# A change to a kernel

A Trainium2 kernel in Tile for eight cores. Each change is traced through the code before it is run; then its result is given, and at the end why.

## The inputs

From the reference program:

~~~python
kernel_name = 'mk_early_fusion_d1_tok_img1024_r4_94a5b7'
~~~

The reference program's inputs, by name, type and shape, before any split over the cores:

~~~text
x: bfloat16 [64, 3, 96, 96]
txt: bfloat16 [64, 77, 256]
L0_tok_W: bfloat16 [256, 768]
L0_tok_b: bfloat16 [256]
L0_tok_cls_token: bfloat16 [1, 1, 256]
L0_tok_pos_enc: bfloat16 [1, 37, 256]
L0_attn_Wq: bfloat16 [256, 256]
L0_attn_bq: bfloat16 [256]
L0_attn_Wk: bfloat16 [256, 256]
L0_attn_bk: bfloat16 [256]
L0_attn_Wv: bfloat16 [256, 256]
L0_attn_bv: bfloat16 [256]
L0_attn_Wo: bfloat16 [256, 256]
L0_attn_bo: bfloat16 [256]
L0_ffn_gate_w: bfloat16 [8, 256]
L0_ffn_w_gate: bfloat16 [8, 128, 256]
L0_ffn_w_up: bfloat16 [8, 128, 256]
L0_ffn_w_down: bfloat16 [8, 256, 128]
~~~

## The kernel

This version passes the check below.

~~~python
from concourse import bass, mybir
from concourse.libnrt import (
    PhysicalAddress,
    get_dma_mask_from_physical,
    logical_to_physical_core_id,
)
BF = mybir.dt.bfloat16
F32 = mybir.dt.float32
ACT = mybir.ActivationFunctionType
OP = mybir.AluOpType
AX = mybir.AxisListType
ENG = mybir.EngineType
NB = 8
T = 114
GB = 4
GT = GB * T
PT = 2 * T
EPS = 1e-5
EVEN = [(0, 114, 0)]
ODD = [(64, 114, 0), (0, 64, 50)]
PIECES = [(0, 2), (2, 2), (4, 1), (5, 1), (6, 1), (7, 1)]
def input_shard_spec():
    cores = ("core_a", "core_b", "hbm")
    return {
        "x": (cores, None, None, None),
        "txt": (cores, None, None),
        "L0_ffn_w_gate": (cores, None, None),
        "L0_ffn_w_up": (cores, None, None),
        "L0_ffn_w_down": (cores, None, None),
    }
def engines(src, dst):
    mask = get_dma_mask_from_physical(src, dst)
    while bin(mask).count("1") > 8:
        mask &= mask - 1
    return mask
def phys_of(arm, rank):
    return logical_to_physical_core_id(
        arm.logical - arm.logical % 8 + rank, arm.node_id_4, trn_type="TRN2"
    )
ORDER = [
    3, 2, 1, 0, 12, 24, 16, 13, 23, 11, 15, 18, 17, 14, 21, 20, 19, 22, 27, 29, 28, 34, 30, 35, 38,
    36, 32, 37, 31, 33, 40, 39, 5, 9, 41, 10, 4, 7, 8, 42, 136, 43, 6, 74, 137, 25, 44, 26, 138,
    139, 45, 46, 47, 141, 51, 75, 59, 48, 57, 76, 142, 140, 49, 60, 50, 145, 55, 143, 58, 79, 198,
    144, 56, 52, 61, 77, 146, 147, 260, 200, 78, 80, 62, 199, 81, 203, 83, 63, 149, 201, 262, 53,
    150, 82, 261, 70, 54, 204, 202, 265, 151, 64, 71, 84, 263, 65, 152, 266, 153, 264, 72, 156, 85,
    73, 154, 66, 207, 157, 269, 67, 267, 155, 158, 87, 86, 205, 68, 206, 159, 88, 162, 69, 89, 161,
    209, 160, 210, 90, 208, 163, 91, 94, 148, 268, 92, 211, 96, 164, 93, 212, 272, 271, 95, 165,
    213, 166, 270, 97, 167, 214, 215, 99, 168, 98, 100, 169, 216, 218, 217, 170, 219, 171, 220, 101,
    273, 221, 180, 172, 102, 274, 222, 173, 181, 275, 174, 178, 103, 175, 182, 104, 179, 176, 276,
    223, 277, 177, 183, 224, 105, 280, 184, 225, 106, 282, 107, 189, 279, 226, 190, 281, 108, 191,
    227, 192, 283, 185, 109, 228, 193, 186, 194, 229, 118, 196, 110, 230, 119, 197, 111, 112, 116,
    120, 113, 363, 231, 121, 285, 114, 117, 115, 122, 187, 232, 123, 364, 188, 195, 124, 284, 233,
    125, 127, 126, 346, 278, 133, 358, 236, 128, 347, 360, 129, 237, 130, 234, 241, 286, 131, 359,
    132, 348, 242, 287, 134, 351, 135, 349, 288, 352, 334, 243, 289, 244, 361, 327, 335, 245, 329,
    235, 246, 240, 290, 238, 322, 328, 247, 239, 291, 339, 323, 248, 330, 341, 340, 292, 249, 251,
    362, 350, 324, 252, 293, 253, 250, 353, 257, 254, 325, 256, 294, 331, 255, 295, 354, 258, 326,
    296, 365, 259, 304, 298, 336, 305, 299, 355, 382, 366, 303, 332, 306, 297, 383, 307, 342, 300,
    302, 367, 308, 337, 375, 377, 309, 343, 333, 376, 387, 310, 338, 378, 389, 301, 388, 384, 311,
    312, 390, 319, 344, 385, 313, 356, 314, 345, 315, 418, 316, 318, 317, 368, 386, 379, 357, 320,
    369, 370, 391, 321, 372, 371, 406, 419, 373, 411, 407, 413, 374, 412, 394, 414, 396, 395, 408,
    397, 399, 409, 401, 400, 415, 398, 380, 410, 402, 392, 381, 403, 420, 404, 393, 421, 416, 405,
    422, 417, 423,
]
ENGINE = {
    31: "ACT", 32: "ACT", 33: "ACT", 35: "ACT", 36: "ACT", 39: "ACT", 45: "ACT", 46: "ACT",
    49: "ACT", 50: "ACT", 56: "DVE", 85: "POOL", 88: "DVE", 132: "DVE", 146: "POOL", 150: "DVE",
    194: "ACT", 208: "POOL", 209: "POOL", 255: "DVE", 256: "ACT", 270: "POOL", 271: "POOL",
    317: "ACT", 318: "DVE", 338: "DVE", 362: "DVE", 374: "DVE", 379: "DVE", 386: "DVE", 398: "DVE",
    403: "DVE", 410: "DVE",
}
class Graph:
    def __init__(self):
        self.ops = []
    def add(self, eng, dur, fn, deps=(), prio=0.0, take=None, give=None, use=None):
        if use is None:
            use = [(t, b) for t in (take, give) if t is not None for b in range(2)]
        deps = tuple(d for d in deps if d is not None)
        self.ops.append((eng, dur, fn, deps, prio, take, give, tuple(use)))
        return len(self.ops) - 1
    def issue(self):
        done, n = set(), len(self.ops)
        for i in ORDER or range(n):
            eng, _, fn, deps, _, _, _, _ = self.ops[i]
            assert done.issuperset(deps)
            done.add(i)
            if fn is None:
                continue
            if isinstance(eng, str):
                fn()
            else:
                fn(ENGINE.get(i, eng[0]))
        assert len(done) == n
def kernel(tc, ins, outs):
    nc = tc.nc
    x, txt = ins["x"], ins["txt"]
    W, bt, cls, pos = (ins["L0_tok_" + n] for n in ("W", "b", "cls_token", "pos_enc"))
    Wq, bq, Wk, bk, Wv, bv, Wo, bo = (
        ins["L0_attn_" + n] for n in ("Wq", "bq", "Wk", "bk", "Wv", "bv", "Wo", "bo")
    )
    gw, wg, wu, wd = (ins["L0_ffn_" + n] for n in ("gate_w", "w_gate", "w_up", "w_down"))
    out = outs[0]
    V, S, P, PE, SP = nc.vector, nc.scalar, nc.gpsimd, nc.tensor, nc.sync
    with (
        tc.sbuf_pool(name="cst", bufs=1) as cp,
        tc.sbuf_pool(name="work", bufs=2) as wp,
        tc.sbuf_pool(name="deep", bufs=4) as dp,
        tc.psum_pool(name="ps", bufs=2) as pp,
        tc.tile_pool(name="scratch", bufs=1, space=bass.MemoryType.DRAM) as rp,
    ):
        tiles = {}
        copy = {"ACT": S.copy, "DVE": V.tensor_copy}
        def bank():
            return pp.tile([128, 512], F32, name="F", bufs=4)
        def bank16():
            return pp.tile([128, 1024], BF, name="F", bufs=4)
        def banks2():
            return pp.tile([128, 2, 512], F32, name="Y", bufs=2)
        h2 = cp.tile([T, NB, 256], F32, name="h2")
        res = [cp.tile([T, c, 256], BF, name=f"res{n}") for n, (_, c) in enumerate(PIECES)]
        G = [cp.tile([T, 8, c, 256], BF, name=f"G{n}") for n, (_, c) in enumerate(PIECES)]
        mine = cp.tile([128, 768], BF, name="mine")
        every = cp.tile([128, 8, 768], BF, name="every")
        xsT = cp.tile([128, 2, NB, T], BF, name="xsT")
        xnat, xT = [], []
        h = cp.tile([T + 1, NB, 256], BF, name="h")
        Wn = [cp.tile([128, 768], BF, name=f"Wn{t}") for t in range(2)]
        for g in range(2):
            xnat.append(cp.tile([72, 16, 6, 16], BF, name=f"xnat{g}"))
            xT.append(cp.tile([128, 3, 2, GB, 64], BF, name=f"xT{g}"))
        def load_x(eng, g):
            eng.dma_start(
                out=xnat[g][:].rearrange("r p n q -> r (p n q)"),
                in_=x[g * GB : (g + 1) * GB]
                .rearrange("b c h w -> (b c h w)")
                .rearrange("(r f) -> r f", f=1536),
            )
        load_x(SP, 0)
        for t in range(2):
            S.dma_start(out=Wn[t][:], in_=W[t * 128 : (t + 1) * 128, :])
        ident = cp.tile([128, 128], BF, name="ident")
        P.memset(ident[:], 0.0)
        P.affine_select(
            out=ident[:], in_=ident[:], compare_op=OP.not_equal, fill=1.0, base=0,
            pattern=[[-1, 128]], channel_multiplier=1,
        )
        for g in range(2):
            P.memset(xT[g][:, :, :, :, 0:1], 0.0)
            P.memset(xT[g][:, :, :, :, 37:64], 0.0)
        pb = cp.tile([97, 256], BF, name="pb")
        V.memset(pb[32:64, :], 0.0)
        V.memset(pb[64:97, :], 0.0)
        P.dma_start(out=pb[0:37, :], in_=pos[0])
        P.dma_start(out=pb[64:65, :], in_=cls[0])
        P.dma_start(out=pb[96:97, :], in_=bt[:].unsqueeze(0))
        he = h[:].rearrange("t (g two) d -> t two g d", two=2)
        te = txt.rearrange("(g two) t d -> two t g d", two=2)
        SP.dma_start(out=he[37:114, 0], in_=te[0])
        SP.dma_start(out=he[0:64, 1], in_=te[1, 13:77])
        SP.dma_start(out=he[101:114, 1], in_=te[1, 0:13])
        load_x(SP, 1)
        zer = cp.tile([128, 512], BF, name="zer")
        V.memset(zer[:], 0.0)
        bk1 = cp.tile([128, 256], BF, name="bk1")
        V.memset(bk1[:], 0.0)
        V.memset(bk1[0:1, :], 1.0)
        bqn = cp.tile([128, 2], BF, name="bqn")
        bvb = cp.tile([T, 256], BF, name="bvb")
        wqn = cp.tile([128, 4, 2, 256], BF, name="wqn")
        def load_w(i, w):
            SP.dma_start(out=wqn[:, i], in_=w.rearrange("(t p) f -> p t f", p=128))
        load_w(1, Wk)
        load_w(2, Wv)
        SP.dma_start(out=bk1[1:2, :], in_=bk[:].unsqueeze(0))
        load_w(0, Wq)
        SP.dma_start(out=bvb[:], in_=bv[:].partition_broadcast(T))
        SP.dma_start(out=bqn[:], in_=bq.rearrange("(j p) -> p j", p=128))
        load_w(3, Wo)
        gwn = cp.tile([8, 256], BF, name="gwn")
        fn = cp.tile([128, 3, 256], BF, name="fn")
        bor = cp.tile([128, 2], BF, name="bor")
        SP.dma_start(out=gwn[:], in_=gw[:])
        SP.dma_start(out=bor[:], in_=bo.rearrange("(j p) -> p j", p=128))
        SP.dma_start(out=fn[:, 0, :], in_=wg[0])
        SP.dma_start(out=fn[:, 1, :], in_=wu[0])
        SP.dma_start(
            out=fn[:, 2, :].rearrange("p (t i) -> p t i", t=2),
            in_=wd[0].rearrange("(t p) i -> p t i", p=128),
        )
        SP.dma_start(out=h[T : T + 1], in_=bo[:].partition_broadcast(NB).unsqueeze(0))
        warm = cp.tile([128, 1], F32, name="warm")
        S.activation(out=warm[:], in_=zer[:, 0:1], func=ACT.Exp)
        sel = cp.tile([97, 2, 64], BF, name="sel")
        P.memset(sel[:], 0.0)
        P.affine_select(
            out=sel[:], in_=sel[:], compare_op=OP.not_equal, fill=1.0, base=0,
            pattern=[[0, 2], [-1, 64]], channel_multiplier=1,
        )
        P.memset(sel[64:65, :, 0:1], 1.0)
        P.memset(sel[96:97, :, 1:37], 1.0)
        ones = cp.tile([128, PT], BF, name="ones")
        V.memset(ones[:], 1.0)
        mhalf = cp.tile([128, 2], F32, name="mhalf")
        V.memset(mhalf[:], -0.5)
        neg1 = cp.tile([128, 1], F32, name="neg1")
        V.memset(neg1[:], -1.0)
        WpT = cp.tile([128, 6, 256], BF, name="WpT")
        wT = cp.tile([128, 2, 3, 256], BF, name="wT")
        woT = cp.tile([128, 2, 272], BF, name="woT")
        def mm(n, cols):
            return n * max(cols, 110) * 0.000525
        def on_act(cols):
            return 0.05 + cols * 0.00084
        def on_dve(cols):
            return 0.07 + cols * 0.00105
        gr = Graph()
        add = gr.add
        def load(t):
            return add("DMA", t, None)
        vxs = [cp.tile([T, 2, 16, 17], BF, name=f"vx{i}") for i in range(4)]
        hm = cp.tile([128, 8], BF, name="hm")
        kvm = cp.tile([128, 2, 8, 17], BF, name="kvm")
        idx = cp.tile([T + 1, T], BF, name="idx")
        iot = cp.tile([128, 8], F32, name="iot")
        def heads():
            P.memset(hm[:], 1.0)
            P.affine_select(
                out=hm[:], in_=hm[:], compare_op=OP.is_ge, fill=0.0, base=0,
                pattern=[[-16, 8]], channel_multiplier=1,
            )
            P.affine_select(
                out=hm[:], in_=hm[:], compare_op=OP.is_ge, fill=0.0, base=15,
                pattern=[[16, 8]], channel_multiplier=-1,
            )
            for j in range(2):
                P.tensor_copy(kvm[:, j], hm[:].unsqueeze(2).to_broadcast([128, 8, 17]))
        def ident_ones():
            P.affine_select(
                out=idx[:], in_=ident[0 : T + 1, 0:T], compare_op=OP.is_ge, fill=1.0, base=T - 1,
                pattern=[[0, T]], channel_multiplier=-1,
            )
        def numbers():
            for e in range(8):
                P.memset(iot[:, e : e + 1], float(e))
        for e, t in (("POOL", 5.15), ("DVE", 1.9), ("ACT", 2.9), ("PE", 0.83)):
            add(e, t, None, [], -99)
        c_vx = [
            add("POOL", 0.14, lambda i=i: P.memset(vxs[i][:, :, :, 16:17], 1.0), [], 20 + i) for i in range(4)
        ]
        c_kvm = add("POOL", 0.9, heads, [], 21)
        c_idx = add("POOL", 0.23, ident_ones, [], 22)
        c_iot = add("POOL", 0.24, numbers, [], 23)
        d_x = [load(2.65), load(6.05)]
        d_w, d_pb = [load(3.3), load(4.35)], load(6.2)
        d_txt = [load(4.2), load(4.7)]
        d_q, d_k, d_v, d_o = load(7.2), load(6.4), load(6.8), load(8.2)
        d_bias, d_g, d_fn = load(7.2), load(8.25), load(10.2)
        bqs = cp.tile([128, 2, 2], F32, name="bqs")
        c_bq = [
            add("POOL", 0.15, lambda: P.tensor_scalar(
                out=bqs[:, 0], in0=bqn[:], scalar1=-1.0, scalar2=0.0, op0=OP.mult, op1=OP.add
            ), [d_bias]),
            add("POOL", 0.15, lambda: P.tensor_scalar(
                out=bqs[:, 1], in0=bqn[:], scalar1=1.0, scalar2=1.0, op0=OP.mult, op1=OP.add
            ), [d_bias]),
        ]
        def warm_up():
            t = bank()
            for i in range(5):
                PE.matmul(t[:], lhsT=zer[:, 0:128], rhs=zer[:], start=True, stop=True)
        o = add("PE", 3.0, warm_up, take=("F", "warm"), prio=-99)
        add("PE", 0.0, None, [o], give=("F", "warm"), prio=-99)
        o_xT = [[], []]
        def x_tokens(g, prio):
            xs = cp.tile([72, 6, 16, 16], BF, name=f"xperm{g}")
            def permute():
                V.tensor_copy(xs[:], xnat[g][:].rearrange("r p n q -> r n p q"))
            def transposes(ph, slot):
                def fn():
                    pt = tiles[slot] = bank16()
                    for nw in range(6):
                        PE.transpose(
                            pt[:, nw * 72 : (nw + 1) * 72],
                            xs[:, nw, ph * 8 : ph * 8 + 8, :].rearrange("r p q -> r (p q)"),
                            ident[0:72, 0:72],
                        )
                return fn
            def evac(ph, c, slot):
                def fn(e):
                    src = tiles[slot][:, 0:432].rearrange(
                        "f (nw b c nh) -> f c b nh nw", nw=6, b=GB, c=3
                    )
                    dst = xT[g][:, c, ph, :, 1:37].rearrange("f b (nh nw) -> f b nh nw", nw=6)
                    copy[e](dst, src[:, c])
                return fn
            a = add("DVE", 0.47, permute, [d_x[g]], prio)
            for ph in range(2):
                slot = ("F", f"x{g}{ph}")
                b = add("PE", 0.4, transposes(ph, slot), [a], prio, take=slot)
                for c in range(3):
                    o_xT[g].append(
                        add(("DVE", "ACT"), (0.215, 0.171), evac(ph, c, slot), [b], prio, give=slot)
                    )
        x_tokens(0, 0)
        o_W = []
        def patch_weights(t):
            slot = ("F", f"W{t}")
            def transposes():
                pt = tiles[slot] = bank16()
                for q in range(6):
                    PE.transpose(
                        pt[:, q * 128 : (q + 1) * 128], Wn[t][:, q * 128 : (q + 1) * 128], ident[:]
                    )
            def evac(e):
                copy[e](
                    WpT[:, :, t * 128 : (t + 1) * 128],
                    tiles[slot][:, 0:768].rearrange("p (q d) -> p q d", q=6),
                )
            a = add("PE", mm(6, 128), transposes, [d_w[t]], 0, take=slot)
            o_W.append(add(("DVE", "ACT"), (0.465, 0.691), evac, [a], 0, give=slot))
        patch_weights(0)
        patch_weights(1)
        x_tokens(1, 6)
        o_wT = {}
        def attn_weights(i, prio, dep, eng):
            slot = ("F", f"wT{i}")
            def transposes():
                pt = tiles[slot] = bank16()
                for k in range(2):
                    for t in range(2):
                        o = (k * 2 + t) * 128
                        PE.transpose(
                            pt[:, o : o + 128], wqn[:, i, t, k * 128 : (k + 1) * 128], ident[:]
                        )
            def evac(e):
                copy[e](
                    wT[:, :, i, :] if i < 3 else woT[:, :, 0:256],
                    tiles[slot][:, 0:512].rearrange("p (k o) -> p k o", k=2),
                )
            a = add("PE", mm(4, 128), transposes, [dep], prio, take=slot)
            o_wT[i] = add(("ACT", "DVE"), (0.478, 0.331), evac, [a], prio, give=slot)
        attn_weights(1, 0, d_k, "ACT")
        attn_weights(2, 0, d_v, "ACT")
        attn_weights(0, 0, d_q, "DVE")
        attn_weights(3, 0, d_o, "ACT")
        gT = cp.tile([128, 2, 16], BF, name="gT")
        cb = cp.tile([128, 8], F32, name="cb")
        gs = cp.tile([8, 6], F32, name="gs")
        gm = cp.tile([8, 2], F32, name="gm")
        gc = cp.tile([8, 256], F32, name="gc")
        gp = cp.tile([8, 512], BF, name="gp")
        bow = cp.tile([128, 2, T], BF, name="bow")
        def split(dst, src, n):
            V.tensor_copy(dst[..., 0:n], src)
            V.tensor_tensor(out=dst[..., n : 2 * n], in0=src, in1=dst[..., 0:n], op=OP.subtract)
        gate_rows = [
            ("POOL", 0.3, lambda: P.tensor_copy(bow[:], bor[:].unsqueeze(2).to_broadcast([128, 2, T]))),
            ("DVE", 0.335, lambda: V.bn_stats(out=gs[:], in_=gwn[:])),
            ("DVE", 0.075, lambda: V.bn_aggr(out=gm[:], in_=gs[:])),
            ("POOL", 0.15, lambda: P.tensor_scalar(
                out=gm[:, 1:2], in0=gm[:, 0:1], scalar1=-1.0, scalar2=0.0, op0=OP.mult, op1=OP.add
            )),
            ("POOL", 0.45, lambda: P.tensor_scalar(
                out=gc[:], in0=gwn[:], scalar1=gm[:, 1:2], scalar2=1.0, op0=OP.add, op1=OP.mult
            )),
            ("POOL", 0.35, lambda: P.tensor_copy(gp[:, 0:256], gc[:])),
            ("POOL", 0.62, lambda: P.tensor_tensor(
                out=gp[:, 256:512], in0=gc[:], in1=gp[:, 0:256], op=OP.subtract
            )),
        ]
        def gate_transposes():
            pt = tiles["gt"] = bank16()
            for hl in range(2):
                for k in range(2):
                    PE.transpose(
                        pt[:, k * 16 + hl * 8 : k * 16 + hl * 8 + 8],
                        gp[:, hl * 256 + k * 128 : hl * 256 + (k + 1) * 128], ident[0:8, 0:8],
                    )
        def gate_copy():
            V.tensor_copy(gT[:], tiles["gt"][:, 0:32].rearrange("p (k e) -> p k e", k=2))
        def gate_products():
            pg = tiles["gg"] = bank()
            for hh in range(2):
                for hl in range(2):
                    for k in range(2):
                        PE.matmul(
                            pg[:, hh * 8 : hh * 8 + 8], lhsT=wqn[:, 3, k, hh * 128 : (hh + 1) * 128],
                            rhs=gT[:, k, hl * 8 : hl * 8 + 8],
                            start=hl == 0 and k == 0, stop=hl == 1 and k == 1,
                        )
            for hl in range(2):
                for k in range(2):
                    PE.matmul(
                        pg[0:T, 16:24], lhsT=bow[:, k, :], rhs=gT[:, k, hl * 8 : hl * 8 + 8],
                        start=hl == 0 and k == 0, stop=hl == 1 and k == 1,
                    )
        def gate_finish():
            pg = tiles["gg"]
            V.tensor_copy(cb[0:T, :], pg[0:T, 16:24])
            split(woT[:, :, 256:272], pg[:, 0:16].rearrange("p (k e) -> p k e", k=2), 8)
        a = None
        for eng, dur, f in gate_rows:
            a = add(eng, dur, f, [d_g, d_bias, a], 12)
        a = add("PE", 0.25, gate_transposes, [a], 0, take=("F", "gt"))
        a = add("DVE", 0.08, gate_copy, [a], 0, give=("F", "gt"))
        a = add("PE", 0.7, gate_products, [a, d_o], 0, take=("F", "gg"))
        o_gate = add("DVE", 0.4, gate_finish, [a, o_wT[3]], 0, give=("F", "gg"))
        def ffn_transposes():
            pt = tiles["fw"] = bank16()
            for i in range(3):
                for k in range(2):
                    PE.transpose(
                        pt[:, (i * 2 + k) * 128 : (i * 2 + k + 1) * 128],
                        fn[:, i, k * 128 : (k + 1) * 128], ident[:],
                    )
        def ffn_weights():
            pt = tiles["fw"]
            S.mul(mine[:, 0:512], pt[:, 0:512], 0.5)
            S.copy(mine[:, 512:768], pt[:, 512:768])
        def gather():
            cc.remote_dma_broadcast_einops(
                every[:], mine[:], remote_sem=cc.sems[len(PIECES)], repeat="R p f -> S p R f"
            )
            cc.wait_inc(cc.sems[len(PIECES)], 16, acquire=[every[:]])
        a = add("PE", 0.5, ffn_transposes, [d_fn], 0, take=("F", "fw"))
        a = add("ACT", 0.75, ffn_weights, [a], 0, give=("F", "fw"))
        a = add("POOL", 0.08, gather, [a])
        d_every = add("DMA", 6.6, None, [a])
        def tile_of(shape, dt, name, p):
            return cp.tile(shape, dt, name=f"{name}{p}")
        o_h = {}
        def embed(p, prio, deps=()):
            g, pr = p // 2, p % 2
            slot = ("F", f"em{p}")
            def fn():
                ph = tiles[slot] = bank()
                for q in range(6):
                    PE.matmul(
                        ph[:, 0:256],
                        lhsT=xT[g][:, q // 2, q % 2, 2 * pr : 2 * pr + 2, :].rearrange("f b n -> f (b n)"),
                        rhs=WpT[:, q, :], start=q == 0, stop=False,
                    )
                PE.matmul(
                    ph[:, 0:256], lhsT=sel[:].rearrange("k b n -> k (b n)"), rhs=pb[:],
                    start=False, stop=True,
                )
            def even(e):
                copy[e](h[0:37, 2 * p], tiles[slot][0:37, 0:256])
            def odd(e):
                copy[e](h[64:101, 2 * p + 1], tiles[slot][64:101, 0:256])
            a = add("PE", mm(7, 256), fn, [*o_xT[g], *o_W, d_pb, *deps], prio, take=slot)
            o_h[2 * p] = add(("ACT", "DVE"), (0.264, 0.331), even, [a, d_txt[0]], prio, give=slot)
            o_h[2 * p + 1] = add(("ACT", "DVE"), (0.264, 0.331), odd, [a, d_txt[1]], prio, give=slot)
        def rstd(mv, name, p, deps, prio):
            rs = tile_of([T, 2], F32, name, p)
            ve = tile_of([T, 2], F32, name + "v", p)
            a = add("POOL", 0.18, lambda: P.tensor_scalar_add(ve[:], mv[:, :, 1], EPS), deps, prio)
            a = add(
                "POOL", 0.67,
                lambda: P.tensor_tensor(out=rs[:], in0=ve[:], in1=mhalf[0:T, :], op=OP.pow), [a], prio,
            )
            return rs, ve, a
        def transpose_pair(name, src, dst, deps, prio):
            slot = ("F", name)
            def transposes():
                pt = tiles[slot] = bank16()
                for k in range(2):
                    for i in range(2):
                        o = (k * 2 + i) * T
                        PE.transpose(pt[:, o : o + T], src[:, i, k * 128 : (k + 1) * 128], ident[0:T, 0:T])
            def evac(e):
                copy[e](dst, tiles[slot][:, 0 : 4 * T].rearrange("p (k i t) -> p k i t", k=2, i=2))
            a = add("PE", 0.3, transposes, deps, prio, take=slot)
            return add(("ACT", "DVE"), (0.431, 0.31), evac, [a], prio, give=slot)
        def moments(mv, p, i, src, deps, prio, give=None, use=None):
            st = tile_of([T, 6], F32, f"st{'ab'[give is not None]}{i}_", p)
            a = add("DVE", 0.335, lambda: V.bn_stats(out=st[:], in_=src()), deps, prio, give=give, use=use)
            return add("DVE", 0.075, lambda: V.bn_aggr(out=mv[:, i, :], in_=st[:]), [a], prio)
        def norm1(p, prio):
            mv = tile_of([T, 2, 2], F32, "mva", p)
            xn = tile_of([T, 2, 256], BF, "xn", p)
            std = tile_of([T, 2], F32, "std", p)
            mn = tile_of([T, 2], F32, "mn", p)
            xnT = tile_of([128, 2, 2, T], BF, "xnT", p)
            ms = [
                moments(mv, p, i, lambda i=i: h[0:T, 2 * p + i, :], [o_h[2 * p + i]], prio) for i in range(2)
            ]
            rs, ve, a = rstd(mv, "rsa", p, ms, prio)
            def shift():
                P.tensor_scalar(
                    out=mn[:], in0=mv[:, :, 0], scalar1=-1.0, scalar2=0.0, op0=OP.mult, op1=OP.add
                )
            def norm(i):
                def fn(e):
                    (V if e == "DVE" else P).tensor_scalar(
                        out=xn[:, i, :], in0=h[0:T, 2 * p + i, :], scalar1=mn[:, i : i + 1],
                        scalar2=rs[:, i : i + 1], op0=OP.add, op1=OP.mult,
                    )
                return fn
            sh = add("POOL", 0.15, shift, ms, prio)
            ns = [add(("DVE", "POOL"), (0.256, 0.527), norm(i), [a, sh], prio) for i in range(2)]
            o_std = add(
                "POOL", 0.15,
                lambda: P.tensor_tensor(out=std[:], in0=ve[:], in1=rs[:], op=OP.mult), [a], prio,
            )
            return xnT, std, transpose_pair(f"xn{p}", xn, xnT[:], ns, prio), o_std
        o_exp = []
        def project(p, prio, xnT, o_xn):
            QT = tile_of([128, 2, PT], BF, "QT", p)
            nq = tile_of([128, 2, PT], F32, "nq", p)
            eq = tile_of([128, 2 * PT], F32, "eq", p)
            ek = tile_of([T, 512], BF, "ek", p)
            kf = tile_of([T, 512], BF, "kf", p)
            sq, sks = ("F", f"q{p}"), (("F", f"k{p}"), ("F", f"v{p}"))
            def queries():
                pq = tiles[sq] = bank()
                for j in range(2):
                    for k in range(2):
                        PE.matmul(
                            pq[:, j * PT : (j + 1) * PT], lhsT=wT[:, k, 0, j * 128 : (j + 1) * 128],
                            rhs=xnT[:, k].rearrange("p b t -> p (b t)"), start=k == 0, stop=k == 1,
                        )
            def relu_q(j):
                def fn():
                    S.activation(
                        out=nq[:, j], in_=tiles[sq][:, j * PT : (j + 1) * PT], func=ACT.Relu,
                        scale=-1.0, bias=bqs[:, 0, j : j + 1],
                    )
                return fn
            def exp_q():
                S.activation(out=eq[:], in_=nq[:].rearrange("p j t -> p (j t)"), func=ACT.Exp, scale=-1.0)
            def phi_q(j):
                def fn():
                    V.scalar_tensor_tensor(
                        out=QT[:, j], in0=tiles[sq][:, j * PT : (j + 1) * PT], scalar=bqs[:, 1, j : j + 1],
                        in1=eq[:, j * PT : (j + 1) * PT], op0=OP.add, op1=OP.max,
                    )
                return fn
            def keys(w):
                def fn():
                    pt = tiles[sks[w]] = bank()
                    for i in range(2):
                        pk = pt[0:T, i * 256 : (i + 1) * 256]
                        for k in range(2):
                            PE.matmul(
                                pk, lhsT=xnT[:, k, i, :], rhs=wT[:, k, 1 + w, :], start=k == 0,
                                stop=w == 1 and k == 1,
                            )
                        if w == 0:
                            PE.matmul(pk, lhsT=ones[:, 0:T], rhs=bk1[:], start=False, stop=True)
                return fn
            def exp_k():
                S.activation(out=ek[:], in_=tiles[sks[0]][0:T, :], func=ACT.Exp, bias=neg1[0:T, :])
            def phi_k():
                V.scalar_tensor_tensor(
                    out=kf[:], in0=ek[:], scalar=1.0, in1=tiles[sks[0]][0:T, :], op0=OP.min, op1=OP.max
                )
            def values():
                V.tensor_tensor(
                    out=vxs[p][:, :, :, 0:16],
                    in0=tiles[sks[1]][0:T, :].rearrange("t (i g d) -> t i g d", i=2, d=16),
                    in1=bvb[:].rearrange("t (g d) -> t g d", d=16).unsqueeze(1).to_broadcast([T, 2, 16, 16]),
                    op=OP.add,
                )
            k0 = add("PE", mm(6, 256), keys(0), [o_xn, o_wT[1], d_bias], prio, take=sks[0])
            k1 = add("PE", mm(4, 256), keys(1), [k0, o_wT[2]], prio, take=sks[1])
            ek_ = add("ACT", 0.571, exp_k, [k0], prio, use=[(sks[0], 0)])
            o_v = add("DVE", 0.602, values, [k1, c_vx[p], d_bias], prio, give=sks[1])
            o_k = add("DVE", 0.602, phi_k, [ek_], prio, give=sks[0])
            q = add("PE", mm(4, 228), queries, [o_xn, o_wT[0], k1], prio, take=sq)
            rq = [add("ACT", 0.331, relu_q(j), [q, *c_bq], prio, use=[(sq, 0)]) for j in range(2)]
            eq_ = add("ACT", 0.471, exp_q, rq, prio)
            o_q = [add("DVE", 0.368, phi_q(j), [eq_, *c_bq], prio, give=sq) for j in range(2)]
            o_exp.extend((eq_, ek_))
            return QT, kf, o_q, o_k, o_v, k1
        def attend(p, prio, QT, kf, o_q, o_k, o_v, _):
            vx = vxs[p]
            kv = tile_of([128, 2, 272], BF, "kv", p)
            z = tile_of([T, 2, 16], F32, "z", p)
            ao = tile_of([T, 2, 256], BF, "ao", p)
            aT = tile_of([128, 2, 2, T], BF, "aT", p)
            s1, s2 = ("Y", f"kv{p}"), ("Y", f"at{p}")
            def outer():
                pkv = tiles[s1] = banks2()
                for i in range(2):
                    for j in range(2):
                        PE.matmul(
                            pkv[:, i, j * 136 : (j + 1) * 136], lhsT=kf[:, i * 256 + j * 128 : i * 256 + (j + 1) * 128],
                            rhs=vx[:, i, j * 8 : (j + 1) * 8, :].rearrange("t g d -> t (g d)"),
                            start=True, stop=True,
                        )
            def mask():
                V.tensor_tensor(
                    out=kv[:], in0=tiles[s1][:, :, 0:272],
                    in1=kvm[:].rearrange("p j g d -> p (j g d)").unsqueeze(1).to_broadcast([128, 2, 272]),
                    op=OP.mult,
                )
            def apply():
                po = tiles[s2] = banks2()
                for i in range(2):
                    for j in range(2):
                        PE.matmul(
                            po[0:T, i, j * 136 : (j + 1) * 136], lhsT=QT[:, j, i * T : (i + 1) * T],
                            rhs=kv[:, i, j * 136 : (j + 1) * 136], start=True, stop=True,
                        )
            def pov():
                return tiles[s2][0:T, :, 0:272].rearrange("t i (g d) -> t i g d", d=17)
            def z_add():
                V.tensor_scalar_add(z[:], pov()[:, :, :, 16], 1e-6)
            def z_inv():
                V.reciprocal(z[:], z[:])
            def scale():
                V.tensor_tensor(
                    out=ao[:].rearrange("t i (g d) -> t i g d", d=16), in0=pov()[:, :, :, 0:16],
                    in1=z[:].unsqueeze(3).to_broadcast([T, 2, 16, 16]), op=OP.mult,
                )
            a = add("PE", mm(4, 136), outer, [o_k, o_v], prio, take=s1)
            a = add("DVE", 0.635, mask, [a, c_kvm], prio, give=s1)
            a = add("PE", mm(4, 136), apply, [a, *o_q], prio, take=s2)
            a = add("DVE", 0.098, z_add, [a], prio, use=[(s2, 0), (s2, 1)])
            a = add("DVE", 0.269, z_inv, [a], prio)
            a = add("DVE", 0.602, scale, [a], prio, give=s2)
            return aT, transpose_pair(f"ao{p}", ao, aT[:], [a], prio)
        o_xs, o_nm, o_ffn, masks, o_res = {}, {}, {}, {}, []
        def route(p, prio, aT, o_aT, xnT, std, o_std):
            b0 = 2 * p
            sl = ("Y", f"wo{p}")
            mv = tile_of([T, 2, 2], F32, "mvb", p)
            xs = tile_of([T, 2, 256], BF, "xs", p)
            l2 = tile_of([T, 2, 16], F32, "l2", p)
            lg, lt = (tile_of([T, 2, 8], F32, n, p) for n in ("lg", "lt"))
            hot = tile_of([T, 2, 8], BF, "hot", p)
            hotT = rp.tile([2 * 8 * T], BF, name=f"hotT{p}")
            mx, ix, rw, mr, mq = (tile_of([T, 2], F32, n, p) for n in ("mx", "ix", "rw", "mr", "mq"))
            sh, sh2 = [T, 2, 8], [T, 2, 16]
            def out_proj(i):
                def fn():
                    if i == 0:
                        tiles[sl] = banks2()
                    pw = tiles[sl]
                    PE.matmul(
                        pw[0:T, i, 0:272], lhsT=aT[:, 0, i, :], rhs=woT[:, 0, :], start=True, stop=False
                    )
                    PE.matmul(pw[0:T, i, 0:256], lhsT=idx[:], rhs=h[:, b0 + i, :], start=False, stop=False)
                    PE.matmul(
                        pw[0:T, i, 0:272], lhsT=aT[:, 1, i, :], rhs=woT[:, 1, :], start=False, stop=True
                    )
                    for k in range(2):
                        PE.matmul(
                            pw[0:T, i, 272:288], lhsT=xnT[:, k, i, :], rhs=gT[:, k, :],
                            start=k == 0, stop=k == 1,
                        )
                return fn
            def keep(i):
                return lambda e: copy[e](h2[:, b0 + i, :], tiles[sl][0:T, i, 0:256])
            def logits1():
                V.tensor_tensor(
                    out=l2[:], in0=tiles[sl][0:T, :, 272:288],
                    in1=std[:].unsqueeze(2).to_broadcast(sh2), op=OP.mult,
                )
            def logits2():
                V.tensor_tensor(out=l2[:], in0=tiles[sl][0:T, :, 256:272], in1=l2[:], op=OP.add)
            def bc(t):
                return t[:].unsqueeze(2).to_broadcast(sh)
            iob = iot[0:T].unsqueeze(1).to_broadcast(sh)
            chain = [
                lambda E: E.tensor_tensor(out=lg[:], in0=l2[:, :, 0:8], in1=l2[:, :, 8:16], op=OP.add),
                lambda E: E.tensor_tensor(
                    out=lg[:], in0=lg[:], in1=cb[0:T].unsqueeze(1).to_broadcast(sh), op=OP.add
                ),
                lambda E: E.tensor_reduce(out=mx[:], in_=lg[:], axis=AX.X, op=OP.max),
                lambda E: E.tensor_tensor(out=lt[:], in0=lg[:], in1=bc(mx), op=OP.is_lt),
                lambda E: E.scalar_tensor_tensor(
                    out=lt[:], in0=lt[:], scalar=8.0, in1=iob, op0=OP.mult, op1=OP.add
                ),
                lambda E: E.tensor_reduce(out=ix[:], in_=lt[:], axis=AX.X, op=OP.min),
                lambda E: E.tensor_tensor(out=hot[:], in0=iob, in1=bc(ix), op=OP.is_equal),
            ]
            def on(f):
                return lambda e: f(P if e == "POOL" else V)
            w = [add("PE", 0.55, out_proj(0), [o_aT, o_gate, c_idx], prio, take=sl, use=[(sl, 0)])]
            w.append(add("PE", 0.55, out_proj(1), [w[0]], prio, use=[(sl, 1)]))
            ms = [
                moments(
                    mv, p, i, lambda i=i: tiles[sl][0:T, i, 0:256], [w[1]], prio, give=sl, use=[(sl, i)]
                )
                for i in range(2)
            ]
            rs, _, o_rs = rstd(mv, "rsb", p, ms, prio)
            keeps = [add(("ACT", "DVE"), (0.264, 0.331), keep(i), [ms[i]], prio, give=sl, use=[(sl, i)]) for i in range(2)]
            a = add("DVE", 0.1, logits1, [w[1], o_std, c_iot], prio, use=[(sl, 0), (sl, 1)])
            a = add("DVE", 0.1, logits2, [a], prio, give=sl)
            o_mx = None
            for n, f in enumerate(chain):
                if n in (2, 5):
                    a = add("DVE", 0.09, lambda f=f: f(V), [a], prio)
                else:
                    a = add(("DVE", "POOL"), (0.09, 0.15), on(f), [a], prio)
                if n == 2:
                    o_mx = a
            b = add(
                ("DVE", "POOL"), (0.07, 0.13),
                on(lambda E: E.tensor_tensor(out=mq[:], in0=mx[:], in1=rs[:], op=OP.mult)),
                [o_mx, o_rs], prio,
            )
            b = add("ACT", 0.1, lambda: S.activation(out=rw[:], in_=mq[:], func=ACT.Tanh, scale=0.5), [b], prio)
            b = add(
                "DVE", 0.07,
                lambda: V.scalar_tensor_tensor(
                    out=rw[:], in0=rw[:], scalar=1.0, in1=rs[:], op0=OP.add, op1=OP.mult
                ), [b], prio,
            )
            c = add(
                ("DVE", "POOL"), (0.07, 0.13),
                on(lambda E: E.scalar_tensor_tensor(
                    out=mr[:], in0=mv[:, :, 0], scalar=-1.0, in1=rw[:], op0=OP.mult, op1=OP.mult
                )), [b], prio,
            )
            def scaled(i):
                def fn(e):
                    if e == "ACT":
                        S.activation(
                            out=xs[:, i, :], in_=h2[:, b0 + i, :], func=ACT.Identity,
                            scale=rw[:, i : i + 1], bias=mr[:, i : i + 1],
                        )
                    else:
                        (V if e == "DVE" else P).tensor_scalar(
                            out=xs[:, i, :], in0=h2[:, b0 + i, :], scalar1=rw[:, i : i + 1],
                            scalar2=mr[:, i : i + 1], op0=OP.mult, op1=OP.add,
                        )
                return fn
            x0, x1 = (
                add(("POOL", "ACT", "DVE"), (0.527, 0.493, 0.323), scaled(i), [c, keeps[i]], prio)
                for i in range(2)
            )
            masks[p] = cp.tile([128, 2, 8, T], BF, name=f"mask{p}")
            def spread():
                SP.dma_start(out=hotT[:].rearrange("(i e t) -> t i e", i=2, e=8), in_=hot[:])
                SP.dma_start(
                    out=masks[p][:].rearrange("p i e t -> p (i e t)"), in_=hotT[:].partition_broadcast(128)
                )
            o_nm[p] = add("DMA", (7.0, 7.0, 8.3, 8.0)[p], spread, [a], prio)
            o_xs[p] = transpose_pair(f"xs{p}", xs, xsT[:, :, b0 : b0 + 2, :], [x0, x1], prio)
        def ffn(b, prio):
            p = b // 2
            xv = [xsT[:, k, b, :] for k in range(2)]
            act = tile_of([128, 8, T], BF, "act", b)
            sgs = [tile_of([128, 4 * T], BF, f"sg{i}_", b) for i in range(2)]
            o_act = []
            def experts(e0, prio):
                sg_, su = ("F", f"g{b}{e0}"), ("F", f"u{b}{e0}")
                sg = sgs[e0 // 4]
                def gate():
                    pg = tiles[sg_] = bank()
                    for i in range(4):
                        o = pg[:, i * T : (i + 1) * T]
                        for k in range(2):
                            PE.matmul(
                                o, lhsT=every[:, e0 + i, k * 128 : (k + 1) * 128], rhs=xv[k],
                                start=k == 0, stop=k == 1,
                            )
                def up():
                    pu = tiles[su] = bank()
                    for i in range(4):
                        for k in range(2):
                            PE.matmul(
                                pu[:, i * T : (i + 1) * T],
                                lhsT=every[:, e0 + i, 256 + k * 128 : 256 + (k + 1) * 128], rhs=xv[k],
                                start=k == 0, stop=k == 1,
                            )
                def silu():
                    S.activation(out=sg[:], in_=tiles[sg_][:, 0 : 4 * T], func=ACT.Silu)
                def prod():
                    V.tensor_tensor(
                        out=act[:, e0 : e0 + 4, :].rearrange("p e t -> p (e t)"),
                        in0=tiles[su][:, 0 : 4 * T], in1=sg[:], op=OP.mult,
                    )
                def select(e):
                    v = act[:, e0 : e0 + 4, :]
                    (V if e == "DVE" else P).tensor_tensor(
                        out=v, in0=v, in1=masks[p][:, b % 2, e0 : e0 + 4, :], op=OP.mult
                    )
                a = add("PE", mm(8, 114), gate, [d_every, o_xs[p]], prio, take=sg_)
                s_ = add("ACT", on_act(456), silu, [a, *o_exp], prio, give=sg_)
                u = add("PE", mm(8, 114), up, [a], prio, take=su)
                u = add("DVE", on_dve(456), prod, [s_, u], prio, give=su)
                o_act.append(add(("POOL", "DVE"), (1.0, 0.31), select, [u, o_nm[p]], prio))
            for e0 in range(0, 8, 4):
                experts(e0, prio)
            sl = ("Y", f"y{b}")
            def down():
                tiles[sl] = banks2()
                for e in range(8):
                    PE.matmul(
                        tiles[sl][0:T, 0, 0:256], lhsT=act[:, e, :], rhs=every[:, e, 512:768],
                        start=e == 0, stop=e == 7,
                    )
            def finish():
                n = next(n for n, (first, count) in enumerate(PIECES) if first <= b < first + count)
                first, count = PIECES[n]
                V.tensor_add(res[n][:, b - first, :], tiles[sl][0:T, 0, 0:256], h2[:, b, :])
            o_ffn[b] = add("PE", mm(8, 256), down, [*o_act, o_ffn[b - 1] if b else None], prio, take=sl)
            o_res.append(add("DVE", 0.335, finish, [o_ffn[b]], prio, give=sl))
        def transmit(n):
            def fn():
                send(cc, n)
            return fn
        def own(n):
            first, count = PIECES[n]
            for b in range(first, first + count):
                for s0, s1, d0 in (EVEN, ODD)[b % 2]:
                    P.dma_start(out=out[b, d0 : d0 + s1 - s0], in_=res[n][s0:s1, b - first, :])
        def send(cc, n):
            for arm in tc.SwitchCoreId([ENG.Pool], n=256):
                rank = arm.logical % 8
                if rank == 0:
                    if n < 4:
                        own(n)
                    continue
                dst = phys_of(arm, 0)
                pa = PhysicalAddress.from_phys(dst)
                mask = engines(arm.pa.phys, dst)
                cc.remote_dma(
                    G[n][:, rank], res[n][:],
                    remote_sem=cc.sems[n], pid=pa.pnc, routing_id=pa.rid, dma_engine_mask=mask,
                    local_sem=cc.sems[len(PIECES) + 1],
                )
                cc.wait_inc(
                    cc.sems[len(PIECES) + 1], bin(mask).count("1"), acquire_for_writing=[res[n][:]],
                    block_collective=n == len(PIECES) - 1,
                )
        def receive(cc):
            ov = out.rearrange("(r b) t d -> b t r d", r=8)
            for arm in tc.SwitchCoreId([ENG.Pool, ENG.SP], n=256):
                if arm.logical % 8:
                    continue
                total = sum(
                    bin(engines(phys_of(arm, r), arm.pa.phys)).count("1")
                    for r in range(1, 8)
                )
                for n, (p, cnt) in enumerate(PIECES):
                    if n >= 4:
                        own(n)
                    cc.wait_inc(
                        cc.sems[n], total, acquire=[G[n][:, r] for r in range(1, 8)]
                    )
                    for b in range(p, p + cnt):
                        for s0, s1, d0 in (EVEN, ODD)[b % 2]:
                            SP.dma_start(out=ov[b, d0 : d0 + s1 - s0, 1:8], in_=G[n][s0:s1, 1:8, b - p, :])
        with tc.collective(
            replica_groups=[list(range(8))], shared_outs=[*(g[:] for g in G), every[:]], sems=len(PIECES) + 2
        ) as cc:
            o_keys = []
            for p in range(4):
                embed(p, 0 * p)
                xnT, std, o_xn, o_std = norm1(p, 0 * p)
                feats = project(p, 0 * p, xnT, o_xn)
                o_keys.append(feats[-1])
                aT, o_aT = attend(p, 0 * p, *feats)
                route(p, 0 * p, aT, o_aT, xnT, std, o_std)
            for b in range(NB):
                ffn(b, 6)
            for n, (first, count) in enumerate(PIECES):
                add("POOL", (1.7, 1.35, 0.75, 0.95, 0.25, 0.25)[n], transmit(n), [o_res[first + count - 1]], 6)
            with tc.manual_schedule(engines={ENG.PE, ENG.Activation, ENG.DVE, ENG.Pool}):
                gr.issue()
            receive(cc)
~~~

## The check

Each version is built for the chip and then run in the instruction-level simulator with its race detector on. The run must end, and the outputs must be finite and agree with the reference within bounds. A version can fail by a data race, a semaphore race, a deadlock, NaN or inf, wrong values, a read of memory that it has not written, or a refusal by the build. The simulator fills memory that was never written with NaN and refuses most reads of bytes that still belong to an earlier tile. Tile gives a tile its slot at its first write; tiles of one tag take their slots in the order in which the code first writes them, while other ready work may be reordered; a deadlock over slots is found when the kernel is built. The race detector takes semaphore waits and drains, with what follows from them, as order. Queue order serves between TensorE's matmuls and transposes, except in the row-tile case below; on another engine it does not order a compute instruction's write after an earlier compute instruction's read, whatever the distance. It also counts as data races, when nothing orders them, two engines on one PSUM bank and 32-partition quadrant, reads included; two matmuls from different row tiles of one tiling mode into one bank and quadrant; and two Pool instructions in which different Q7 cores both read or both write the same 16 partitions, the cores being counted from each operand's start partition. A wait on an engine's compute instruction covers its earlier compute instructions. Most reads of SBUF or PSUM bytes last written under another tensor's name are refused, padding included.

## Change 1, to the kernel above

~~~diff
--- before.py
+++ after.py
@@ -38,35 +38,38 @@
         arm.logical - arm.logical % 8 + rank, arm.node_id_4, trn_type="TRN2"
     )
 ORDER = [
-    3, 2, 1, 0, 12, 24, 16, 13, 23, 11, 15, 18, 17, 14, 21, 20, 19, 22, 27, 29, 28, 34, 30, 35, 38,
-    36, 32, 37, 31, 33, 40, 39, 5, 9, 41, 10, 4, 7, 8, 42, 136, 43, 6, 74, 137, 25, 44, 26, 138,
-    139, 45, 46, 47, 141, 51, 75, 59, 48, 57, 76, 142, 140, 49, 60, 50, 145, 55, 143, 58, 79, 198,
-    144, 56, 52, 61, 77, 146, 147, 260, 200, 78, 80, 62, 199, 81, 203, 83, 63, 149, 201, 262, 53,
-    150, 82, 261, 70, 54, 204, 202, 265, 151, 64, 71, 84, 263, 65, 152, 266, 153, 264, 72, 156, 85,
-    73, 154, 66, 207, 157, 269, 67, 267, 155, 158, 87, 86, 205, 68, 206, 159, 88, 162, 69, 89, 161,
-    209, 160, 210, 90, 208, 163, 91, 94, 148, 268, 92, 211, 96, 164, 93, 212, 272, 271, 95, 165,
-    213, 166, 270, 97, 167, 214, 215, 99, 168, 98, 100, 169, 216, 218, 217, 170, 219, 171, 220, 101,
-    273, 221, 180, 172, 102, 274, 222, 173, 181, 275, 174, 178, 103, 175, 182, 104, 179, 176, 276,
-    223, 277, 177, 183, 224, 105, 280, 184, 225, 106, 282, 107, 189, 279, 226, 190, 281, 108, 191,
-    227, 192, 283, 185, 109, 228, 193, 186, 194, 229, 118, 196, 110, 230, 119, 197, 111, 112, 116,
-    120, 113, 363, 231, 121, 285, 114, 117, 115, 122, 187, 232, 123, 364, 188, 195, 124, 284, 233,
-    125, 127, 126, 346, 278, 133, 358, 236, 128, 347, 360, 129, 237, 130, 234, 241, 286, 131, 359,
-    132, 348, 242, 287, 134, 351, 135, 349, 288, 352, 334, 243, 289, 244, 361, 327, 335, 245, 329,
-    235, 246, 240, 290, 238, 322, 328, 247, 239, 291, 339, 323, 248, 330, 341, 340, 292, 249, 251,
-    362, 350, 324, 252, 293, 253, 250, 353, 257, 254, 325, 256, 294, 331, 255, 295, 354, 258, 326,
-    296, 365, 259, 304, 298, 336, 305, 299, 355, 382, 366, 303, 332, 306, 297, 383, 307, 342, 300,
-    302, 367, 308, 337, 375, 377, 309, 343, 333, 376, 387, 310, 338, 378, 389, 301, 388, 384, 311,
-    312, 390, 319, 344, 385, 313, 356, 314, 345, 315, 418, 316, 318, 317, 368, 386, 379, 357, 320,
-    369, 370, 391, 321, 372, 371, 406, 419, 373, 411, 407, 413, 374, 412, 394, 414, 396, 395, 408,
-    397, 399, 409, 401, 400, 415, 398, 380, 410, 402, 392, 381, 403, 420, 404, 393, 421, 416, 405,
-    422, 417, 423,
+    3, 2, 1, 0, 19, 20, 14, 24, 18, 13, 21, 23, 17, 12, 11, 16, 15, 22, 27, 29, 28, 34, 38, 36, 35,
+    37, 40, 39, 30, 7, 41, 10, 33, 31, 8, 32, 42, 136, 9, 4, 6, 43, 5, 51, 137, 26, 46, 74, 25, 138,
+    139, 44, 45, 141, 47, 140, 59, 57, 75, 142, 52, 50, 143, 76, 60, 145, 144, 55, 49, 79, 48, 53,
+    56, 77, 198, 147, 80, 54, 78, 146, 83, 58, 81, 149, 61, 82, 200, 260, 150, 199, 203, 84, 201,
+    151, 261, 204, 62, 202, 262, 85, 63, 263, 152, 153, 207, 265, 86, 156, 205, 264, 154, 206, 87,
+    158, 155, 157, 70, 210, 208, 88, 159, 162, 209, 148, 89, 64, 71, 163, 65, 90, 161, 91, 72, 73,
+    160, 94, 92, 164, 96, 66, 266, 165, 95, 211, 267, 67, 166, 268, 68, 93, 212, 97, 167, 213, 272,
+    269, 271, 69, 168, 99, 270, 215, 100, 98, 214, 169, 101, 218, 216, 170, 219, 171, 220, 217, 102,
+    221, 172, 273, 103, 223, 274, 180, 174, 275, 181, 173, 175, 222, 182, 178, 176, 179, 183, 276,
+    177, 104, 277, 184, 105, 224, 189, 280, 225, 190, 106, 282, 191, 278, 107, 226, 192, 194, 281,
+    227, 185, 108, 228, 193, 283, 186, 109, 229, 196, 187, 110, 230, 197, 188, 195, 118, 111, 119,
+    231, 112, 351, 120, 285, 116, 121, 232, 122, 113, 352, 123, 284, 114, 233, 115, 279, 358, 236,
+    124, 360, 127, 242, 125, 353, 128, 243, 359, 126, 133, 129, 244, 237, 234, 346, 130, 241, 131,
+    354, 117, 348, 347, 132, 235, 361, 286, 240, 363, 238, 287, 239, 134, 364, 365, 135, 245, 288,
+    349, 322, 246, 289, 327, 366, 251, 323, 247, 334, 248, 290, 252, 350, 328, 253, 336, 291, 335,
+    329, 254, 367, 249, 337, 255, 292, 339, 293, 324, 330, 256, 340, 341, 250, 325, 355, 257, 258,
+    294, 331, 259, 295, 338, 342, 375, 304, 298, 370, 343, 376, 305, 299, 362, 372, 371, 303, 387,
+    296, 306, 389, 307, 373, 326, 388, 377, 308, 297, 390, 382, 309, 300, 378, 332, 301, 383, 302,
+    310, 313, 311, 344, 314, 312, 333, 319, 315, 316, 317, 356, 345, 318, 418, 384, 357, 320, 374,
+    368, 385, 321, 379, 391, 386, 406, 369, 399, 407, 419, 401, 400, 394, 402, 396, 395, 408, 397,
+    411, 409, 413, 412, 380, 414, 403, 398, 392, 381, 415, 420, 410, 404, 393, 421, 416, 405, 422,
+    417, 423,
 ]
 ENGINE = {
-    31: "ACT", 32: "ACT", 33: "ACT", 35: "ACT", 36: "ACT", 39: "ACT", 45: "ACT", 46: "ACT",
-    49: "ACT", 50: "ACT", 56: "DVE", 85: "POOL", 88: "DVE", 132: "DVE", 146: "POOL", 150: "DVE",
-    194: "ACT", 208: "POOL", 209: "POOL", 255: "DVE", 256: "ACT", 270: "POOL", 271: "POOL",
-    317: "ACT", 318: "DVE", 338: "DVE", 362: "DVE", 374: "DVE", 379: "DVE", 386: "DVE", 398: "DVE",
-    403: "DVE", 410: "DVE",
+    31: "ACT", 32: "ACT", 33: "ACT", 35: "ACT", 36: "ACT", 39: "ACT", 44: "ACT", 45: "ACT",
+    48: "ACT", 49: "ACT", 50: "ACT", 52: "DVE", 58: "DVE", 84: "POOL", 88: "DVE", 120: "POOL",
+    121: "POOL", 124: "POOL", 127: "POOL", 130: "POOL", 135: "DVE", 147: "POOL", 150: "DVE",
+    182: "POOL", 188: "POOL", 189: "POOL", 192: "POOL", 208: "POOL", 244: "POOL", 245: "POOL",
+    247: "POOL", 248: "POOL", 250: "POOL", 251: "POOL", 255: "ACT", 259: "DVE", 270: "POOL",
+    271: "POOL", 293: "DVE", 302: "DVE", 303: "DVE", 306: "POOL", 307: "POOL", 309: "POOL",
+    313: "POOL", 317: "ACT", 318: "ACT", 331: "DVE", 362: "DVE", 374: "DVE", 386: "DVE", 391: "DVE",
+    398: "DVE", 410: "DVE", 415: "DVE",
 }
 class Graph:
     def __init__(self):
~~~

### Trace

**1. The diff.**
- Hunk 1a replaces the list `ORDER`. It changes the trace order of the 424 graph ops, and with it the first-write order of PSUM tag "F" (4 slots of one bank), not that of "Y" (2 slots of two banks).
- Hunk 1b replaces the dict `ENGINE`. It changes which engine some multi-engine ops run on: evacuations, `norm`, `select`, the logits chain, `mq`, `mr` and `scaled`. No shape, index or semaphore line changes.

**2. Numbering.** Counting the `add` calls gives these indices.
- 0-3 are idle ops, 4-7 `c_vx`, 8 kvm, 9 idx, 10 iot, 11-24 loads, 25-26 `c_bq`, 27-28 warm-up.
- 29-37 are `x_tokens(0)`, 38-41 the patch weights, 42-50 `x_tokens(1)`, 51-58 `attn_weights` 1, 2, 0, 3.
- 59-69 are the gate, and 70-73 the FFN weights and gather.
- Each pair p has 62 ops from 74, 136, 198 and 260. Each ffn(b) has 12 ops from 322 + 12b. Transmits are 418-423.

The total is 424, which matches `assert len(done) == n` if the list is complete. Walking it, 4-10, 11-24, 29-73 and each pair's and batch's ops all turn up, including the moved 278 and 279.

**3. Does any op get an engine that its function cannot take?** `copy` holds only "ACT" and "DVE", so a "POOL" entry on an evacuation would raise a KeyError.
- POOL entries 84, 147, 208, 270, 271 are `norm(i)` at pair offsets 10 and 11, SBUF only.
- 120, 121, 124, 182, 188, 244, 245, 247, 248, 250, 306, 307, 309 are chain positions 0, 1, 3, 4 and 6. None is position 2 or 5, the `tensor_reduce` ops, which are added as plain "DVE" with a no-argument function.
- 127, 189, 251, 313 are `mq`; 130 and 192 are `mr`.
- ACT entries 255, 317, 318 are `scaled`, whose ACT branch exists. 44, 45, 48, 49, 50 are x evacuations.
- DVE entries 52, 58, 88, 135, 150, 259, 293, 302, 303 are copies. 331, 362, 374, 386, 391, 398, 410, 415 are `select`.

Every entry names an engine in its op's own tuple.

**4. Does a Pool op now reach PSUM?** The Trainium skill's PSUM page states that GpSimd cannot touch PSUM. Chain 0 reads `l2[:, :, 0:8]`, an SBUF tile from `tile_of`; the PSUM reads sit in `logits1` and `logits2`, both fixed on "DVE". `cb`, `iot`, `mx`, `rs`, `mv` and `rw` are all `cp` tiles. The new Pool operands are SBUF.

**5. Are the Pool instructions legal?** New on Pool are `scalar_tensor_tensor` (124, 130, 192, 248), `is_lt` (247, 309) and `is_equal` into bf16 `hot` (188, 250). `tensor_tensor` on Pool is used already (`op=OP.pow`, `op=OP.subtract`). The Trainium skill does not say whether Pool takes `scalar_tensor_tensor`. The printed tuples offer ("DVE", "POOL") for these ops, but that is intent, not proof. This stays an open risk.

**6. Q7 core overlap.** Every new Pool operand is `[T, ...]` or `[0:T]`, starting at partition 0, so core k serves the same 16 partitions throughout. A Pool read of a Pool result, such as 121 reading `lg` after 120, has a tracked dependency on the same tile and stays in one core's partitions.

**7. Are dependencies met in the first trips?** 34 now precedes 30; both need only 29, which stands before. 38 needs 13 and 40 needs 14, both listed. Embed 136 needs 31-33, 35-37, 39, 41 and 15; 32 is the last of them, two entries ahead of 136. 147 needs 144 and 145, 151 needs 150, 52 and 22, and 156 needs 56 and 152: all earlier.

**8. Middle trips.**
- 164 needs 163, 160 and 161: earlier. 170 needs 169, 69 and 9: earlier.
- Silu 352 needs every exp: 97, 159, 221, 283 and 91, 153, 215, 277. The last, 283, precedes it.
- 351 needs 73 and 197, both before.
- 127 needs 122 and 115; 130 needs 129; 131 needs 130 and 116; 132 needs 117.
- 313 needs 308 and 301, in that order.

Reads outside the lists: `cb` at 121 follows 69 through 108, and `iot` follows 10 through 118. Neither is read before its write.

**9. Last trips.** 332, 344, 356, 368, 380, 392, 404, 416 keep down order, each after its two selects (332 after 326 and 331; 416 after 410 and 415). Transmits follow their finishes: 418 after 345, 419 after 369, 420 after 381, 421 after 393, 422 after 405, 423 after 417.

**10. Can the slots of "F" lock?** Live counts in trace order:
- Start: 34, 38 (2); 36, 35, 37 free one; 40; 39 frees; 30; 41 frees; 33, 31, 32 leave 0.
- Then 136, 43, 51, 74 (4); 138 and 45 free two; 47, 57 (4); 52 and 76 free two before 55.
- Middle: 89, 94, 66, 211 (4); 67 frees 66 before 68 makes 4; 93 and 212 free two before 213.
- Later: 275, 276, 280, 106 (4); 278 and 107 free two; 196, 230 (4); 197, 231 free before 351.
- The ffn part peaks at 3, for example 372, 387, 389.

The count never exceeds 4, so each first write has a slot whose readers are already traced.

**11. "Y".** 170 and 102 make 2; 179 is the last reader of pair 1's `wo` tile, 105 of pair 0's `at`. 226 and 108 make 2; 229 frees before 232. 286 comes after 117 freed 108. 332 joins 294; 302 frees 294 before 344. 333 frees before 356, and 393 before 416. The peak is 2.

**12. PSUM banks.** Could an ACT keep at 116 collide with DVE 112 or 118? They use one tile, and Tile serialises same-bank pairs of two engines within a tensor. Matmul groups are unchanged inside each function, so no `start` lands in an open group of another tile.

**13. Collective.** `gather` (72) comes after 71, alone in its place on Pool, and needs nothing that peers produce later. Sends keep indices 0-5 in order, so the waits on `cc.sems[len(PIECES) + 1]` keep their sequence. Pool op 379 after 418 needs 378 and 257, both already traced, so no peer waits in a circle.

**14. Weighing.** No order, slot or race fault was found. The riskiest new access is `scalar_tensor_tensor` on Pool with the broadcast `iob`; its operands close as SBUF at partition 0 through `iot[0:T].unsqueeze(1)`, and only the instruction's support remains open. The forecast is a pass, with a build refusal as the next likeliest result.

Verdict before the run: it passes the check (chance of passing: 86 in 100).

### Result

The version was refused by the build.

~~~text
ValueError: I-809: Engine Pool is invalid for TensorScalarPtr instruction. Must be DVE. A scalar_tensor_tensor runs only on the Vector engine (DVE), and the compiler refuses the program. Use nc.vector.scalar_tensor_tensor
~~~

## Trying a fix

Step 5 lists the instructions: I-809 refuses scalar_tensor_tensor on Pool. Entries 124 and 248 are chain position 4 of pairs 0 and 2; 130 and 192 are mr of pairs 0 and 1. Removing all four makes ENGINE.get fall back to "DVE", the first name in each op's own tuple.

~~~diff
--- before.py
+++ after.py
@@ -65,7 +65,7 @@
     31: "ACT", 32: "ACT", 33: "ACT", 35: "ACT", 36: "ACT", 39: "ACT", 44: "ACT", 45: "ACT",
     48: "ACT", 49: "ACT", 50: "ACT", 52: "DVE", 58: "DVE", 84: "POOL", 88: "DVE", 120: "POOL",
-    121: "POOL", 124: "POOL", 127: "POOL", 130: "POOL", 135: "DVE", 147: "POOL", 150: "DVE",
-    182: "POOL", 188: "POOL", 189: "POOL", 192: "POOL", 208: "POOL", 244: "POOL", 245: "POOL",
-    247: "POOL", 248: "POOL", 250: "POOL", 251: "POOL", 255: "ACT", 259: "DVE", 270: "POOL",
+    121: "POOL", 127: "POOL", 135: "DVE", 147: "POOL", 150: "DVE",
+    182: "POOL", 188: "POOL", 189: "POOL", 208: "POOL", 244: "POOL", 245: "POOL",
+    247: "POOL", 250: "POOL", 251: "POOL", 255: "ACT", 259: "DVE", 270: "POOL",
     271: "POOL", 293: "DVE", 302: "DVE", 303: "DVE", 306: "POOL", 307: "POOL", 309: "POOL",
     313: "POOL", 317: "ACT", 318: "ACT", 331: "DVE", 362: "DVE", 374: "DVE", 386: "DVE", 391: "DVE",
~~~

All four scalar_tensor_tensor calls that reached Pool now run on DVE, and the other pairs' 186, 254, 310 and 316 have no entry. ORDER, the dependencies and the PSUM first writes stay as they were, so slot counts do not move. The refusal may have hidden another: is_lt at 247 and 309 and is_equal at 188 and 250 are still on Pool. That risk is modest, so a pass is likely. Chance of passing: 84 in 100.

The patched version was refused by the build.

~~~text
AssertionError: tensor_tensor on nc.gpsimd: is_equal with in0 dt.float32, in1 dt.float32 and out dt.bfloat16 has no Pool-engine datapath: with a floating-point out the Pool engine runs only pow, or add, subtract and mult on floating-point inputs (neuron-cc: NCC_IBIR766 "the Pool engine only supports pow/add/subtract/mult for float TensorTensor", or NCC_IXCG966 / NCC_IXCG083 when in0 is a 32- or 64-bit integer); use nc.vector.tensor_tensor
~~~

### A second try, on top of the first

The first fault is gone: the build now stops at another that it hid. The first patch fell short by keeping comparisons on Pool. The message refuses is_equal with two float32 inputs and a bfloat16 out; with a floating-point out Pool runs pow, or add, subtract and mult. That is chain position 6, which writes hot from iob and ix: entries 188 and 250, set by hunk 1b. Position 3, is_lt of lg and mx into float32 lt, breaks the same rule: entries 247 and 309. Those four must fall back to "DVE", the first name of their tuple. The tensor_tensor calls left on Pool by new entries are 120, 121, 182, 244, 245, 306, 307 (add) and 127, 189, 251, 313 (mult), all float32, so they can stay.

~~~diff
--- before.py
+++ after.py
@@ -66,7 +66,7 @@
     48: "ACT", 49: "ACT", 50: "ACT", 52: "DVE", 58: "DVE", 84: "POOL", 88: "DVE", 120: "POOL",
     121: "POOL", 127: "POOL", 135: "DVE", 147: "POOL", 150: "DVE",
-    182: "POOL", 188: "POOL", 189: "POOL", 208: "POOL", 244: "POOL", 245: "POOL",
-    247: "POOL", 250: "POOL", 251: "POOL", 255: "ACT", 259: "DVE", 270: "POOL",
-    271: "POOL", 293: "DVE", 302: "DVE", 303: "DVE", 306: "POOL", 307: "POOL", 309: "POOL",
+    182: "POOL", 189: "POOL", 208: "POOL", 244: "POOL", 245: "POOL",
+    251: "POOL", 255: "ACT", 259: "DVE", 270: "POOL",
+    271: "POOL", 293: "DVE", 302: "DVE", 303: "DVE", 306: "POOL", 307: "POOL",
     313: "POOL", 317: "ACT", 318: "ACT", 331: "DVE", 362: "DVE", 374: "DVE", 386: "DVE", 391: "DVE",
     398: "DVE", 410: "DVE", 415: "DVE",
~~~

No comparison is left on Pool in the routing chain; the entries that stay there are float32 add and mult, the tensor_scalar of norm, and mult in select, all within the rule printed in the message. ORDER and the PSUM first writes are untouched: a recount of "F" peaks at 4 and "Y" at 2. The remaining risk is a fault in the new order or a race that the build refusals hid, so a pass is likely. Chance of passing: 88 in 100.

The patched version passed the check.

The pass confirms that the build accepts the table without the eight entries, and that no race, slot fault or wrong value was behind the refusals; the patched version was not run on a chip. The patch cures the fault for the check. One sentence of the second try claims too much: the rule in the message covers `tensor_tensor` alone, so it does not vouch for the `tensor_scalar` of `norm`, which the passing kernel already ran on Pool, and `select` has no "POOL" entry but reaches Pool as the first name of its tuple. The patch gives up eight of the nineteen new Pool placements in the routing chain, `mq` and `mr`. The ("DVE", "POOL") tuples of positions 3, 4 and 6 and of `mr` still offer Pool and should be narrowed.

## Why change 1 failed

Two rules of the build decide the case, both given by its messages: a `scalar_tensor_tensor` runs only on the Vector engine, and a Pool `tensor_tensor` with a floating-point output takes only `pow`, or `add`, `subtract` and `mult` on floating-point inputs, so no comparison.

Before the change, `ENGINE` gave "POOL" only to `norm` ops, so the default `eng[0]`, "DVE", kept all these lines legal.

On a chip. The build refuses this version, so no program exists and nothing reaches a chip.

The trace in hindsight. Step 5 reached the first fault. It named "`scalar_tensor_tensor` (124, 130, 192, 248)" as new on Pool, noted that the printed tuples are "intent, not proof", and left the question open. Step 14 then gave it little weight: it called the operands closed as SBUF at partition 0 and forecast a pass. Operand placement says nothing about whether the engine has the instruction.

Step 5 also named the second fault, "`is_lt` (247, 309) and `is_equal` into bf16 `hot` (188, 250)", and answered it only with "`tensor_tensor` on Pool is used already". That use was arithmetic, with `pow`, `subtract` and `mult`. It is no evidence for a comparison, because the operation and the dtypes decide as well as the instruction. Step 14 was therefore wrong that only the support of `scalar_tensor_tensor` remained open.

The printed code held a warning. In the passing kernel every issued `scalar_tensor_tensor` ran on V: `phi_q`, `phi_k`, the `rw` op, and 124, 130 and their counterparts by default. The two comparisons of the chain ran there by default too, so the passing run was no evidence for either on Pool.

Step 3's conclusion, "Every entry names an engine in its op's own tuple", is true but shows only that the lookup succeeds. Step 7's "34 now precedes 30" reports a move that the diff does not make: the old `ORDER` already had "29, 28, 34, 30". The slip changes nothing in the verdict.

To carry over. When a table moves ops to another engine, resolve each id to its instruction, its operation and its dtypes, and ask whether the passing version ever issued that combination there; a tuple that merely allows the engine is no proof. `scalar_tensor_tensor` must stay on the Vector engine, and so, as the message puts it, must a `tensor_tensor` with a floating-point output unless it is `pow`, or `add`, `subtract` or `mult` on floating-point inputs.
